# A change to a kernel

A Trainium2 kernel in raw Bass. Each change is traced through the code before it is run; then its result is given, and at the end why.

## The inputs

From the reference program:

~~~python
kernel_name = 'mk_vit_tower_d1_tok_img1024_r4_e47d9e'
~~~

The reference program's inputs, by name, type and shape:

~~~text
x: float32 [64, 3, 96, 96]
L0_tok_cls_token: float32 [1, 1, 256]
L0_tok_cls_pos_embedding: float32 [1, 1, 256]
L0_tok_ln1_g: float32 [768]
L0_tok_ln1_b: float32 [768]
L0_tok_W: float32 [768, 256]
L0_tok_bias: float32 [256]
L0_tok_ln2_g: float32 [256]
L0_tok_ln2_b: float32 [256]
L0_attn_Wqkv: float32 [256, 768]
L0_attn_bqkv: float32 [768]
L0_attn_Wout: float32 [256, 256]
L0_attn_bout: float32 [256]
L0_ffn_W1: float32 [1024, 256]
L0_ffn_b1: float32 [1024]
L0_ffn_W2: float32 [256, 1024]
L0_ffn_b2: float32 [256]
~~~

## The kernel

This version passes the check below. Parts that the changes do not touch are left out, as marked.

~~~python
from contextlib import ExitStack
import numpy as np
import concourse.bass as bass
from concourse import mybir
ALU = mybir.AluOpType
ACT = mybir.ActivationFunctionType
AX = mybir.AxisListType
F32 = mybir.dt.float32
BF16 = mybir.dt.bfloat16
B, CH, IMG, PS = 64, 3, 96, 16
HP = IMG // PS
TOK = HP * HP + 1
D = 256
NH, HD = 16, 16
F = 1024
PD = CH * PS * PS
KP = PD // 128
NT = B * TOK // 128
RL = B * TOK - 128 * NT
COLS = B * TOK
NP = B // 2
PW = 2 * TOK
K3 = 3 * TOK
SPAN = 64 + TOK
V3 = 3 * TOK
VW = HD + 1
HC = NH // 2
VROW = 2 * HC * VW
LAG = 9
HB = LAG - 2
EPS = 1e-5
MAGIC = 12582912.0
QB = 127.0
NW = F * D
def head_order():
    return [4 * r + 2 * c + e for c in range(2) for r in range(4) for e in range(2)]
def shape_constants():
    token = np.minimum(128 * np.arange(NT + 1)[None, :] + np.arange(128)[:, None], B * TOK - 1)
# ... lines 39 to 50 left out
    pe = np.zeros((128, D), np.float32)
    for r in range(K3):
        if r % TOK:
            y, x = divmod(r % TOK - 1, HP)
            ax, ay = np.float32(x) * om, np.float32(y) * om
            pe[r] = np.concatenate([np.sin(ax), np.cos(ax), np.sin(ay), np.cos(ay)])
    return np.concatenate([np.eye(128), vmask, pmask, taken, patch, ~patch, hot, pe,
                           cos.reshape(128, -1), sin.reshape(128, -1)], 1).astype(np.float32)
FTAB = 128 + NH + 2 + 2 + 2 + TOK + D
NTAB = FTAB + 2 * (NT + 1) * HD
def live(t, n):
    return not isinstance(t, int) or 0 <= t < n
def steps(eng, body, first, last, end, begin=0):
    for s in range(begin, first):
        body(s, s % 2)
    with eng.Fori(first, last - 1, 2) as s:
        body(s, 0)
        body(s + 1, 1)
    for s in range(last, end):
        body(s, s % 2)
def vit_block(nc, a, out):
    with ExitStack() as ctx:
        def sb(name, shape, dt=F32):
            return ctx.enter_context(nc.sbuf_tensor(name, shape, dt))
        def sem(name):
            return ctx.enter_context(nc.semaphore(name))
# ... lines 77 to 91 left out
        w2t = sb("w2t", [128, 8, D], BF16)
        pos_rows = sb("pos_rows", [K3, 5 * D], BF16)
        PE_ROWS, C_ROWS, QK_ROWS, O_ROWS = (0, D), (D, 2 * D), (2 * D, 4 * D), (4 * D, 5 * D)
        hot = sb("hot", [K3, COLS], BF16)
        onesf = sb("onesf", [128, 128])
        ones_c = sb("ones_c", [128, 1])
# ... lines 98 to 108 left out
        vsc = nc.dram_tensor("vsc", (COLS + 16, VROW), F32, kind="Internal").ap()
        def carve(region, layout):
            at, made = 0, []
            for shape, dt in layout:
                n = int(np.prod(shape)) // (2 if dt == BF16 else 1)
                part = region[:, at:at + n]
                at += n
# ... lines 116 to 122 left out
            assert at <= region.shape[1], (at, region.shape)
            return made
        early = qkT[:, :, :].rearrange("p m c -> p (m c)")
        w_raw, offs, brow, bhi, bres, bmid = carve(early, [
            ([KP, D], F32), ([7 * D], F32), ([2 * D], F32), ([5 * D], BF16), ([5 * D], F32), ([5 * D], BF16)])
        cls0, cls1, b2n, bfix, qko = (offs[0:K3, a * D:b * D] for a, b in ((0, 1), (1, 2), (2, 3), (3, 4), (4, 7)))
        pix = ximg[:, :, :].rearrange("p t n -> p (t n)")
        GPX = 6 * PD
# ... lines 131 to 138 left out
        ps = ctx.enter_context(nc.psum_tensor("ps", [128, 8, 512], F32))
        names = (
            "apart ld_tab ld_pe ld_rot ld_w0 ld_w1 ld_byp ld_offs ld_rows ld_g2 ld_wide ld_qk ld_v ld_o ld_f1 ld_f2 "
            "cset crow bmix b_hi b_res b_mid b_done wg_done hot_done "
            "x_stat x_aggr x_var x_rstd x_nmr x_norm x_turned x_evac y_ready pos_ready y_stat y_aggr y_var y_rstd y_mid h_ready "
            "h_stat h_aggr h_var h_rstd h_nmr h_norm h_turned h_canvas qk_ready qk_rot qk_sum qk_turned qk_canvas "
            "w_abs w_tot w_sc w_rc w_q w_done "
# ... lines 146 to 152 left out
        S = {n: sem(n) for n in names}
        ld_x = [sem(f"ld_x{t}") for t in range(NT + 1)]
        def cols(canvas, t, n):
            return canvas[:, :, bass.ds(128 * t, n)]
        def spread_row(v, n, parts=128):
            return bass.AP(v.tensor, v.offset, [[0, parts], [1, n]])
        def two(name, shape, dt=F32):
            return [sb(f"{name}{u}", shape, dt) for u in range(2)]
        xn = two("xn", [128, PD])
        xT = two("xT", [128, KP, 128])
# ... lines 163 to 169 left out
        hn = two("hn", [128, D])
        qa = two("qa", [128, 2 * D])
        qb = two("qb", [128, 2 * D])
        def rows(t):
            return RL if isinstance(t, int) and t == NT else 128
        def war(eng, s, t, behind=2):
            if not isinstance(t, int) or t >= behind:
                eng.wait_ge(S[s], t - behind + 1)
        def apart(eng, s, n):
            eng.wait_ge(s, n)
            eng.sem_inc(S["apart"], 1)
        ps_xT = bass.AP(ps, 0, [[4096, 128], [128, KP], [1, 128]])
        def ps_y(u):
            return ps[:, 2 + u, 0:D]
        ps_pos = ps[:, 4, 0:D]
        ps_hT = ps[:, 5, 0:D].rearrange("p (k c) -> p k c", k=2)
        ps_v = ps[:, 5, D:2 * D]
        def qk_bank(t):
            return 3 if t > NT - LAG + 1 and t % 2 else 6
        def ps_qk(t):
            return ps[:, qk_bank(t), :]
        ps_qkT = ps[:, 7, :].rearrange("p (k c) -> p k c", k=4)
        ps_s = bass.AP(ps, 0, [[4096, 128], [512, 4], [TOK, 4], [1, TOK]])
        ps_w = ps[:, 2, D:D + 2]
        O_AT = NH * VW
        def ps_pT(b):
            return bass.AP(ps, 512 * b, [[4096, 128], [128, 4], [64, 2], [1, TOK]])
        def ps_aT(u):
            return bass.AP(ps, 512 * (6 + u) + O_AT, [[4096, 128], [SPAN, 2], [64, 2], [1, TOK]])
        def ps_o(u):
            return ps[0:SPAN, 6 + u, 0:NH * VW].rearrange("p (h c) -> p h c", c=VW)
        def tiles_of(p):
            return (PW * p + PW - 1) // 128 + 1
        ps_z = ps[:, 0, 0:D]
        ps_nT = ps[:, 1, 0:D].rearrange("p (k c) -> p k c", k=2)
        ps_f = bass.AP(ps, 1024, [[4096, 128], [1, F]])
        ps_n2T = bass.AP(ps, 2048, [[4096, 128], [128, 8], [1, 128]])
        def ps_e(u):
            return ps[:, 6 + u, 0:D]
        block = ctx.enter_context(nc.Block())
        @block.sync
        def _(sp):
            def load_x(t):
                n = rows(t)
                sp.dma_start(ximg[0:n, t, :], a["x"][128 * t:128 * t + n, :]).then_inc(ld_x[t], 16)
            w_rows = a["W"].rearrange("(k p) n -> p k n", p=128)
            load_x(0)
            sp.dma_start(w_raw[:, 0:3, :], w_rows[:, 0:3, :]).then_inc(S["ld_w0"], 16)
            sp.dma_start(w_raw[:, 3:6, :], w_rows[:, 3:6, :]).then_inc(S["ld_w1"], 16)
            load_x(1)
            load_x(2)
            sp.wait_ge(S["ld_offs"], 16)
            load_x(3)
            sp.dma_start(offs[:, 4 * D:7 * D], spread_row(a["offsets"][4 * D:7 * D], 3 * D, 128)).then_inc(S["ld_rows"], 16)
            sp.dma_start(w_o[:], a["Wo"].rearrange("(k p) n -> p k n", p=128)).then_inc(S["ld_o"], 16)
            sp.wait_ge(S["x_norm"], 1)
            load_x(4)
            sp.dma_start(w_qk[:], a["Wqk"].rearrange("(k p) n -> p k n", p=128)).then_inc(S["ld_qk"], 16)
            sp.wait_ge(S["x_norm"], 2)
            load_x(5)
            sp.dma_start(w_v[:], a["Wv"].rearrange("(k p) n -> p k n", p=128)).then_inc(S["ld_v"], 16)
            sp.wait_ge(S["x_norm"], 3)
            load_x(6)
            sp.dma_start(tab[:, FTAB:NTAB], a["table"][:, FTAB:NTAB]).then_inc(S["ld_rot"], 16)
            sp.wait_ge(S["x_norm"], 4)
            load_x(7)
            sp.dma_start(wide[:, D:2 * D + F], spread_row(a["rows"][D:2 * D + F], D + F)).then_inc(S["ld_wide"], 16)
            for t in range(8, NT + 1):
                load_x(t)
            def store_values(t):
                n = 128 if t < NT else RL + 16
                sp.wait_ge(S["v_evac"], t + 1)
                sp.dma_start(vsc[128 * t:128 * t + n, :], vt[t % 2][0:n, :, :, :].rearrange("p e g c -> p (e g c)")
                             ).then_inc(S[f"v_stored{t % 2}"], 16)
            def load_values(p):
                if p < 4:
                    sp.wait_ge(S["v_zero"], p + 1)
                else:
                    sp.wait_ge(S["o_ready"], p - 3)
                for e in range(2):
                    src = bass.AP(vsc.tensor, PW * p * VROW + e * HC * VW,
                                  [[VROW, 48], [TOK * VROW, 2], [1, HC * VW]])
                    sp.dma_start(vb[p % 4][64 * e:64 * e + 48, :, e, :], src).then_inc(S[f"vb{p % 4}"], 16)
            sp.wait_ge(S["x_norm"], 6)
            sp.dma_start(w1[:], a["W1"].rearrange("(k p) n -> p k n", p=128)).then_inc(S["ld_f1"], 16)
            sp.dma_start(w2[:], a["W2"].rearrange("(k p) n -> p k n", p=128)).then_inc(S["ld_f2"], 16)
            for t in range(NT):
                store_values(t)
            sp.wait_ge(S["v_stored0"], 16 * (NT // 2))
            sp.wait_ge(S["v_stored1"], 16 * (NT // 2))
            for p in range(4):
                load_values(p)
            store_values(NT)
            sp.wait_ge(S["v_stored0"], 16 * (NT // 2 + 1))
            for p in range(4, NP):
                load_values(p)
            flat_out = out.rearrange("b t d -> (b t) d")
            for t in range(NT + 1):
                sp.wait_ge(S["e_out"], t + 1)
                n = rows(t)
                sp.dma_start(flat_out[128 * t:128 * t + n, :], ob[t % 2][0:n, :]).then_inc(S[f"stored{t % 2}"], 16)
            sp.wait_ge(S["stored0"], 16 * (NT // 2 + 1))
            sp.wait_ge(S["stored1"], 16 * (NT // 2))
        @block.tensor
        def _(pe):
            def patch_offset():
                pe.wait_ge(S["ld_w0"], 16)
                pe.wait_ge(S["ld_byp"], 16)
                for k in range(KP):
                    if k == 3:
                        pe.wait_ge(S["ld_w1"], 16)
                    mm = pe.matmul(ps[0:K3, 6, 0:D], bass.AP(byp, k, [[2 * KP + 2, 128], [0, K3]]), w_raw[:, k, :],
                                   start=(k == 0), stop=(k == KP - 1))
                mm.then_inc(S["crow"], 1)
            def out_offset():
                pe.wait_ge(S["ld_o"], 16)
                for k in range(2):
                    mm = pe.matmul(ps[0:K3, 7, 0:D], bass.AP(byp, 2 * KP + k, [[2 * KP + 2, 128], [0, K3]]),
                                   w_o[:, k, :], start=(k == 0), stop=(k == 1))
                mm.then_inc(S["orow"], 1)
            def add_rows(dst, t, which, only=False):
                a0, a1 = which
                return pe.matmul(dst, hot[:, bass.ds(128 * t, rows(t))], pos_rows[:, a0:a1], start=only, stop=True)
            def turn_pixels(t):
                pe.wait_ge(S["x_norm"], t + 1)
                war(pe, "x_evac", t, 1)
                n = rows(t)
                for k in range(KP):
                    mm = pe.transpose(ps_xT[:, k, 0:n], xn[t % 2][0:n, 128 * k:128 * k + 128], ident[0:n, 0:n])
                mm.then_inc(S["x_turned"], 1)
            def patch_product(t):
                pe.wait_ge(S["x_evac"], t + 1)
                war(pe, "y_mid", t)
                if t == 0:
                    pe.wait_ge(S["wg_done"], 2)
                n, dst = rows(t), ps_y(t % 2)
                for k in range(KP):
                    pe.matmul(dst[0:n, :], xT[t % 2][:, k, 0:n], w_in[:, k, :], start=(k == 0), stop=False)
                if t >= 2:
                    product_offset(t)
            def product_offset(t):
                if t >= 2:
                    pe.wait_ge(S["hot_done"], min(t, 16))
                add_rows(ps_y(t % 2)[0:rows(t), :], t, C_ROWS).then_inc(S["y_ready"], 1)
            def position_rows(t):
                war(pe, "h_ready", t, 1)
                add_rows(ps_pos[0:rows(t), :], t, PE_ROWS, only=True).then_inc(S["pos_ready"], 1)
            def value_product(t):
                pe.wait_ge(S["h_canvas"], min(t + HB - 1, NT + 1))
                war(pe, "v_evac", t, 1)
                if t == 0:
                    pe.wait_ge(S["ld_v"], 16)
                n = rows(t)
                for k in range(2):
                    mm = pe.matmul(ps_v[0:n, :], hnT[t % HB][:, k, 0:n], w_v[:, k, :], start=(k == 0), stop=(k == 1))
                mm.then_inc(S["v_ready"], 1)
            def turn_h(t):
                pe.wait_ge(S["h_norm"], t + 1)
                war(pe, "h_canvas", t, 1)
                war(pe, "v_evac", t, HB)
                n = rows(t)
                for k in range(2):
                    mm = pe.transpose(ps_hT[:, k, 0:n], hn[t % 2][0:n, 128 * k:128 * k + 128], ident[0:n, 0:n])
                mm.then_inc(S["h_turned"], 1)
            def qk_product(t):
                pe.wait_ge(S["h_canvas"], t + 1)
                war(pe, "qk_rot", t, 2 if t > NT - LAG + 1 else 1)
                if t == 0:
                    pe.wait_ge(S["ld_qk"], 16)
                    pe.wait_ge(S["b_done"], 2)
                if qk_bank(t) == 3:
                    pe.wait_ge(S["y_mid"], NT)
                n, dst = rows(t), ps_qk(t)
                for k in range(2):
                    pe.matmul(dst[0:n, :], hnT[t % HB][:, k, 0:n], w_qk[:, k, :], start=(k == 0), stop=False)
                add_rows(dst[0:n, :], t, QK_ROWS).then_inc(S["qk_ready"], 1)
            def turn_qk(t):
                pe.wait_ge(S["qk_sum"], t + 1)
                war(pe, "qk_canvas", t, 1)
                n = rows(t)
                for k in range(4):
                    mm = pe.transpose(ps_qkT[:, k, 0:n], qa[t % 2][0:n, 128 * k:128 * k + 128], ident[0:n, 0:n])
                mm.then_inc(S["qk_turned"], 1)
            def weight_total():
                pe.wait_ge(S["w_abs"], 2)
                pe.wait_ge(S["y_mid"], 13)
                pe.matmul(ps_w, onesf[:, :], wabs[:, :], start=True, stop=True).then_inc(S["w_tot"], 1)
            def early_step(s):
                turn_pixels(s)
                patch_product(s - 1)
                if s == 5:
                    out_offset()
                position_rows(s - 2)
                turn_h(s - 3)
            def patch_step(s):
                if live(s - 2, NT + 1):
                    position_rows(s - 2)
                if live(s - LAG - 2, NT + 1):
                    turn_qk(s - LAG - 2)
                if live(s - 1, NT + 1):
                    if s == 15:
                        weight_total()
                    patch_product(s - 1)
                if live(s, NT + 1):
                    turn_pixels(s)
                if live(s - LAG, NT + 1):
                    qk_product(s - LAG)
                    value_product(s - LAG)
                if live(s - 3, NT + 1):
                    turn_h(s - 3)
            pe.wait_ge(S["cset"], 1)
            for i in range(13):
                pe.matmul(ps[:, 7, 0:128], onesf[:, :], onesf[:, :], start=True, stop=True)
            patch_offset()
            pe.wait_ge(S["ld_tab"], 16)
            turn_pixels(0)
            patch_product(0)
            turn_pixels(1)
            patch_product(1)
            turn_pixels(2)
            pe.wait_ge(S["hot_done"], 1)
            pe.wait_ge(S["b_done"], 1)
            product_offset(0)
            product_offset(1)
            position_rows(0)
            for s in range(3, LAG):
                early_step(s)
            for s in range(LAG, NT + LAG + 1):
                patch_step(s)
            def scores(p):
                pe.wait_ge(S["qk_canvas"], tiles_of(p))
                war(pe, "s_sub", p, 1)
                for c in range(2):
                    for r in range(4):
                        for i in range(2):
                            at0 = PW * p + TOK * i
                            rhs = bass.AP(qkT, qkT[32 * r:32 * r + 32, 2 + c, at0:at0 + TOK].offset,
                                          [[6 * COLS, 32], [2 * COLS, 2], [1, TOK]])
                            dst = ps[64 * i:64 * i + TOK, r, 2 * TOK * c:2 * TOK * c + 2 * TOK]
                            mm = pe.matmul(dst.rearrange("p (e t) -> p e t", e=2),
                                           qkT[32 * r:32 * r + 32, c, at0:at0 + TOK], rhs, start=True, stop=True)
                mm.then_inc(S["s_ready"], 1)
            def turn_probs(p, b):
                pe.wait_ge(S["s_exp"], p + 1)
                war(pe, f"p_evac{b}", p, 1)
                for g in range(4):
                    at0 = 2 * 64 * (4 * (b - 4) + g)
                    flat = pr[p % 2][:, :, :].rearrange("p h t -> p (h t)")
                    mm = pe.transpose(ps[:, b, 128 * g:128 * g + 128], flat[:, at0:at0 + 128], ident)
                mm.then_inc(S[f"p_turned{b}"], 1)
            def turn_out(p):
                pe.wait_ge(S["o_norm"], p + 1)
                for m in range(2):
                    at0 = O_AT + SPAN * m
                    mm = pe.transpose(ps[:, 6 + p % 2, at0:at0 + SPAN], at[p % 4][0:SPAN, 128 * m:128 * m + 128],
                                      ident[0:SPAN, 0:SPAN])
                mm.then_inc(S["o_turned"], 1)
            def attend(p):
                war(pe, "o_canvas", p)
                if p < 2:
                    pe.wait_ge(S["a_init"], p + 1)
                pe.wait_ge(S["p_evac4"], p + 1)
                pe.wait_ge(S["p_evac5"], p + 1)
                pe.wait_ge(S[f"vb{p % 4}"], 32 * (p // 4 + 1))
                for g in range(HC):
                    for i in range(2):
                        rhs = vb[p % 4][:, i, :, VW * g:VW * g + VW]
                        dst = ps[64 * i:64 * i + TOK, 6 + p % 2, 2 * VW * g:2 * VW * g + 2 * VW]
                        mm = pe.matmul(dst.rearrange("p (e c) -> p e c", e=2), pT[p % 2][:, g, i, :], rhs,
                                       start=True, stop=True)
                mm.then_inc(S["o_ready"], 1)
            def attention_step(s):
                if live(s, NP):
                    scores(s)
                if live(s - 3, NP):
                    turn_out(s - 3)
                if live(s - 2, NP):
                    attend(s - 2)
                if live(s - 1, NP):
                    turn_probs(s - 1, 4)
                    turn_probs(s - 1, 5)
            pe.wait_ge(S["y_mid"], NT + 1)
            pe.wait_ge(S["qk_rot"], NT)
            attention_step(0)
            patch_step(NT + LAG + 1)
            pe.wait_ge(S["h_ready"], NT + 1)
            pe.wait_ge(S["v_evac"], NT + 1)
            attention_step(1)
            patch_step(NT + LAG + 2)
            for s in range(2, NP + 1):
                attention_step(s)
            pe.wait_ge(S["ld_o"], 16)
            pe.wait_ge(S["w_done"], 2)
            def out_product(t):
                pe.wait_ge(S["o_canvas"], min(NP, (128 * t + 127) // PW + 1))
                war(pe, "r_sum", t, 1)
                n = rows(t)
                for k in range(2):
                    pe.matmul(ps_z[0:n, :], qkT[:, k, 128 * t:128 * t + n], w_o[:, k, :], start=(k == 0), stop=False)
                add_rows(ps_z[0:n, :], t, O_ROWS).then_inc(S["z_ready"], 1)
            def turn_n(t):
                pe.wait_ge(S["r_rnd"], t + 1)
                war(pe, "n_evac", t, 1)
                n = rows(t)
                for k in range(2):
                    mm = pe.transpose(ps_nT[:, k, 0:n], hn[t % 2][0:n, 128 * k:128 * k + 128], ident[0:n, 0:n])
                mm.then_inc(S["n_turned"], 1)
            def up(t):
                pe.wait_ge(S["n_evac"], t + 1)
                war(pe, "f_sum", t, 1)
                n = rows(t)
                for j in range(2):
                    for k in range(2):
                        mm = pe.matmul(ps_f[0:n, 512 * j:512 * j + 512], nT[t % 2][:, k, 0:n],
                                       w1t[:, k, 512 * j:512 * j + 512], start=(k == 0), stop=(k == 1))
                mm.then_inc(S["f_ready"], 1)
            def turn_hidden(t):
                pe.wait_ge(S["f_rnd"], t + 1)
                war(pe, "f_evac", t, 1)
                n = rows(t)
                for k in range(8):
                    mm = pe.transpose(ps_n2T[:, k, 0:n], hd[t % 3][0:n, 128 * k:128 * k + 128], ident[0:n, 0:n])
                mm.then_inc(S["f_turned"], 1)
            def down(t):
                pe.wait_ge(S["f_evac"], t + 1)
                war(pe, "e_out", t)
                n = rows(t)
                for k in range(8):
                    mm = pe.matmul(ps_e(t % 2)[0:n, :], n2T[t % 2][:, k, 0:n], w2t[:, k, :], start=(k == 0),
                                   stop=(k == 7))
                mm.then_inc(S["e_ready"], 1)
            def ffn_step(s):
# ... lines 502 to 509 left out
                if live(s - 3, NT + 1):
                    up(s - 3)
            attention_step(NP + 1)
            ffn_step(0)
            attention_step(NP + 2)
            for s in range(1, NT + 8):
                ffn_step(s)
        @block.vector
        def _(v):
# ... lines 519 to 523 left out
            def htile(t):
                return h[:, :, :].rearrange("p t d -> p (t d)")[:, bass.ds(D * t, D)]
            def pixel_stats(t):
                v.wait_ge(ld_x[t], 16)
                n = rows(t)
                for j in range(2):
                    v.bn_stats(st[t % 2][0:n, j, :], ximg[0:n, t, PD // 2 * j:PD // 2 * (j + 1)]
                               ).then_inc(S["x_stat"], 1)
            def pixel_mean(t):
                v.wait_ge(S["x_stat"], 2 * t + 2)
                war(v, "x_nmr", t)
                n = rows(t)
                v.bn_aggr(mv[t % 2][0:n, 0, :], st[t % 2][0:n, 0:2, :]).then_inc(S["x_aggr"], 1)
            def pixel_var(t):
                v.wait_ge(S["x_aggr"], t + 1)
                war(v, "x_norm", t)
                n = rows(t)
                v.tensor_scalar(rs[t % 2][0:n, 0:1], mv[t % 2][0:n, 0, 1:2], EPS, None, ALU.add
                                ).then_inc(S["x_var"], 1)
            def y_stats(t):
                v.wait_ge(S["y_ready"], t + 1)
                n = rows(t)
                v.bn_stats(st[t % 2][0:n, 2, :], ps_y(t % 2)[0:n, :]).then_inc(S["y_stat"], 1)
            def y_mean(t):
                v.wait_ge(S["y_stat"], t + 1)
                n = rows(t)
                v.bn_aggr(mv[t % 2][0:n, 1, :], st[t % 2][0:n, 2, :]).then_inc(S["y_aggr"], 1)
            def y_var(t):
                v.wait_ge(S["y_aggr"], t + 1)
                n = rows(t)
                v.tensor_scalar(rs[t % 2][0:n, 1:2], mv[t % 2][0:n, 1, 1:2], EPS, None, ALU.add
                                ).then_inc(S["y_var"], 1)
            def y_centre(t):
                n = rows(t)
                v.scalar_tensor_tensor(out=ymid[t % 2][0:n, :], in0=ps_y(t % 2)[0:n, :], scalar=mv[t % 2][0:n, 1, 0:1],
                                       in1=g2[0:n, :], op0=ALU.subtract, op1=ALU.mult).then_inc(S["y_mid"], 1)
            def h_first(t):
                v.wait_ge(S["y_rstd"], t + 1)
                v.wait_ge(S["y_mid"], t + 1)
                v.wait_ge(S["pos_ready"], t + 1)
                n = rows(t)
                v.scalar_tensor_tensor(out=h[0:n, t, :], in0=ymid[t % 2][0:n, :], scalar=rs[t % 2][0:n, 1:2],
                                       in1=ps_pos[0:n, :], op0=ALU.mult, op1=ALU.add).then_inc(S["h_ready"], 1)
            def h_stats(t):
                v.wait_ge(S["h_ready"], t + 1)
                n = rows(t)
                v.bn_stats(st[t % 2][0:n, 3, :], h[0:n, t, :]).then_inc(S["h_stat"], 1)
            def h_mean(t):
                v.wait_ge(S["h_stat"], t + 1)
                war(v, "h_norm", t)
                n = rows(t)
                v.bn_aggr(mv[t % 2][0:n, 2, :], st[t % 2][0:n, 3, :]).then_inc(S["h_aggr"], 1)
            def h_var(t):
                v.wait_ge(S["h_aggr"], t + 1)
                n = rows(t)
                v.tensor_scalar(rs[t % 2][0:n, 2:3], mv[t % 2][0:n, 2, 1:2], EPS, None, ALU.add
                                ).then_inc(S["h_var"], 1)
            def tcol(o):
                return tab[0:K3, o:o + 1]
            def leave_out(out, part, less, src):
                return v.scalar_tensor_tensor(out=out, in0=part, scalar=tcol(taken_o + less), in1=src,
                                              op0=ALU.mult, op1=ALU.add)
            qo, py = slice(2 * D, 5 * D), slice(0, 2 * D)
# ... lines 587 to 598 left out
            v.wait_ge(S["ld_tab"], 16)
            v.wait_ge(S["ld_offs"], 16)
            v.tensor_tensor(cls0, cls0, cls1, ALU.add).then_inc(S["bmix"], 1)
            v.wait_ge(S["ld_pe"], 16)
            v.scalar_tensor_tensor(out=b2n, in0=b2n, scalar=tcol(patch_o), in1=tab[0:K3, pe_o:pe_o + D],
                                   op0=ALU.mult, op1=ALU.add).then_inc(S["bmix"], 1)
            v.wait_ge(S["bmix"], 2)
            v.scalar_tensor_tensor(out=brow[0:K3, 0:D], in0=cls0, scalar=tcol(cls_o), in1=b2n,
                                   op0=ALU.mult, op1=ALU.add).then_inc(S["bmix"], 1)
            v.wait_ge(S["crow"], 1)
            v.tensor_tensor(bfix, ps[0:K3, 6, 0:D], bfix, ALU.add).then_inc(S["bmix"], 1)
            v.wait_ge(S["bmix"], 4)
            v.tensor_scalar(brow[0:K3, D:2 * D], bfix, tcol(patch_o), None, ALU.mult).then_inc(S["bmix"], 1)
            pixel_stats(2)
            pixel_mean(2)
            pixel_var(2)
            v.wait_ge(S["b_hi"], 1)
            leave_out(bres[0:K3, py], bhi[0:K3, py], 0, brow[0:K3, :]).then_inc(S["b_res"], 1)
            v.wait_ge(S["b_mid"], 1)
            leave_out(pos_rows[:, py], bmid[0:K3, py], 1, bres[0:K3, py]).then_inc(S["b_done"], 1)
            nh = 2 * NH
            def rotate_cos(t):
                u = t % 2
                v.wait_ge(S["qk_ready"], t + 1)
                war(v, "qk_turned", t)
                n = rows(t)
                if t == 0:
                    v.wait_ge(S["ld_rot"], 16)
                cosb = bass.AP(tab, cos_o + HD * t, [[NTAB, n], [0, nh], [1, HD]])
                v.tensor_tensor(qa[u][0:n, :].rearrange("p (h d) -> p h d", d=HD),
                                ps_qk(t)[0:n, :].rearrange("p (h d) -> p h d", d=HD), cosb, ALU.mult)
            def rotate_sin(t):
                u = t % 2
                n = rows(t)
                sinb = bass.AP(tab, sin_o + HD * t, [[NTAB, n], [0, nh], [HD // 2, 2], [1, HD // 2]])
                turned = bass.AP(ps, qk_bank(t) * 512 + 1, [[4096, n], [HD, nh], [-1, 2], [2, HD // 2]])
                v.tensor_tensor(qb[u][0:n, :].rearrange("p (h a i) -> p h a i", a=2, i=HD // 2), turned, sinb,
                                ALU.mult).then_inc(S["qk_rot"], 1)
            v.wait_ge(S["ld_g2"], 16)
            def weight_scales():
                v.wait_ge(S["w_tot"], 1)
                v.tensor_scalar(wsc[:, :], ps_w, 1.0 / NW, EPS, ALU.mult, ALU.max).then_inc(S["w_sc"], 1)
                v.wait_ge(S["w_sc"], 1)
                v.reciprocal(wrc[:, :], wsc[:, :]).then_inc(S["w_rc"], 1)
            def patch_step(s):
                if live(s - 3, NT + 1):
                    h_mean(s - 3)
                if live(s - LAG - 1, NT + 1):
                    rotate_cos(s - LAG - 1)
                if live(s - 3, NT + 1):
                    h_var(s - 3)
                if live(s - LAG - 1, NT + 1):
                    rotate_sin(s - LAG - 1)
                if live(s - 2, NT + 1):
                    y_stats(s - 2)
                if s == 16:
                    weight_scales()
                if live(s + 1, NT + 1):
                    pixel_stats(s + 1)
                if live(s - 2, NT + 1):
                    y_mean(s - 2)
                if live(s + 1, NT + 1):
                    pixel_mean(s + 1)
                if live(s - 2, NT + 1):
                    y_var(s - 2)
                if live(s + 1, NT + 1):
                    pixel_var(s + 1)
                if live(s - 2, NT + 1):
                    y_centre(s - 2)
                    h_first(s - 2)
                    h_stats(s - 2)
            for s in range(2, NT + LAG + 1):
                patch_step(s)
                if s == 5:
                    v.wait_ge(S["ld_rows"], 16)
                    v.wait_ge(S["orow"], 1)
                    v.tensor_tensor(qko[:, 2 * D:3 * D], ps[0:K3, 7, 0:D], qko[:, 2 * D:3 * D], ALU.add).then_inc(S["bmix"], 1)
                if s == 6:
                    v.wait_ge(S["b_hi"], 2)
                    leave_out(bres[0:K3, qo], bhi[0:K3, qo], 0, qko).then_inc(S["b_res"], 1)
                if s == 8:
                    v.wait_ge(S["b_mid"], 2)
                    leave_out(pos_rows[:, qo], bmid[0:K3, qo], 1, bres[0:K3, qo]).then_inc(S["b_done"], 1)
            def soften(p):
                u = p % 2
                v.wait_ge(S["s_ready"], p + 1)
                v.tensor_reduce(mx[u][:, :].rearrange("p (r h) -> p r h", r=4), ps_s, AX.X, ALU.max
                                ).then_inc(S["s_max"], 1)
                v.wait_ge(S["s_max"], p + 1)
                war(v, "p_turned5", p)
                v.tensor_tensor(pr[u][:, :, 0:TOK].rearrange("p (r h) t -> p r h t", r=4), ps_s,
                                mx[u][:, :].rearrange("p (r h) -> p r h", r=4).unsqueeze(3)
                                .to_broadcast([128, 4, 4, TOK]), ALU.subtract).then_inc(S["s_sub"], 1)
            def normalise(p):
                u = p % 2
                v.wait_ge(S["o_ready"], p + 1)
                v.reciprocal(rec[u][0:SPAN, :].unsqueeze(2), ps_o(u)[:, :, HD:VW]).then_inc(S["o_rec"], 1)
                v.wait_ge(S["o_rec"], p + 1)
                war(v, "o_turned", p, 4)
                v.tensor_tensor(at[p % 4][0:SPAN, :].rearrange("p (h c) -> p h c", c=HD), ps_o(u)[:, :, 0:HD],
                                rec[u][0:SPAN, :].unsqueeze(2).to_broadcast([SPAN, NH, HD]), ALU.mult
                                ).then_inc(S["o_norm"], 1)
            def attention_step(s):
                if live(s - 3, NP):
                    normalise(s - 3)
                if live(s, NP):
                    soften(s)
            v.wait_ge(S["p_zero"], 1)
            attention_step(0)
            patch_step(NT + LAG + 1)
            v.wait_ge(S["qk_rot"], NT + 1)
            v.memset(ps[:, 6, 0:NH * VW], 1.0).then_inc(S["a_init"], 1)
            attention_step(1)
            v.wait_ge(S["qk_canvas"], NT + 1)
            v.memset(ps[:, 7, 0:NH * VW], 1.0).then_inc(S["a_init"], 1)
            for s in range(2, NP + 3):
                attention_step(s)
            def residual(t):
                v.wait_ge(S["z_ready"], t + 1)
                n = rows(t)
                v.tensor_tensor(h[0:n, t, :], ps_z[0:n, :], h[0:n, t, :], ALU.add).then_inc(S["r_sum"], 1)
            def token_stats(t):
                v.wait_ge(S["r_sum"], t + 1)
                n = rows(t)
                v.bn_stats(st[t % 2][0:n, 0, :], h[0:n, t, :]).then_inc(S["r_stat"], 1)
            def token_mean(t):
                v.wait_ge(S["r_stat"], t + 1)
                war(v, "r_norm", t)
                n = rows(t)
                v.bn_aggr(mv[t % 2][0:n, 3, :], st[t % 2][0:n, 0, :]).then_inc(S["r_aggr"], 1)
            def token_var(t):
                v.wait_ge(S["r_aggr"], t + 1)
                n = rows(t)
                v.tensor_scalar(rs[t % 2][0:n, 3:4], mv[t % 2][0:n, 3, 1:2], EPS, None, ALU.add
                                ).then_inc(S["r_var"], 1)
            def largest(x, c, src, t, before):
                v.wait_ge(S[before], t + 1)
                n = rows(t)
                v.tensor_reduce(sc[t % 8][0:n, c:c + 1], src[0:n, :], AX.X, ALU.max, apply_absolute_value=True
                                ).then_inc(S[f"{x}_amax"], 1)
            def step_size(x, c, t):
                v.wait_ge(S[f"{x}_amax"], t + 1)
                n = rows(t)
                v.tensor_scalar(sc[t % 8][0:n, c + 1:c + 2], sc[t % 8][0:n, c:c + 1], EPS, 1.0 / QB, ALU.max,
                                ALU.mult).then_inc(S[f"{x}_xs"], 1)
            def steps_per_unit(x, c, t):
                v.wait_ge(S[f"{x}_xs"], t + 1)
                n = rows(t)
                v.reciprocal(sc[t % 8][0:n, c + 2:c + 3], sc[t % 8][0:n, c + 1:c + 2]).then_inc(S[f"{x}_rc"], 1)
            def hidden_sum(t):
                if t == 0:
                    v.wait_ge(S["ld_wide"], 16)
                v.wait_ge(S["f_ready"], t + 1)
                v.wait_ge(S["r_dsc"], t + 1)
                war(v, "f_turned", t, 3)
                n = rows(t)
                v.scalar_tensor_tensor(out=hd[t % 3][0:n, :], in0=ps_f[0:n, :], scalar=sc[t % 8][0:n, 3:4],
                                       in1=fb1[0:n, :], op0=ALU.mult, op1=ALU.add).then_inc(S["f_sum"], 1)
            def finish(t):
                u = t % 2
                v.wait_ge(S["e_ready"], t + 1)
                v.wait_ge(S["r_bias"], t + 1)
                v.wait_ge(S["f_dsc"], t + 1)
                if t >= 2:
                    v.wait_ge(S[f"stored{u}"], 8 * (t - u))
                n = rows(t)
                v.scalar_tensor_tensor(out=ob[u][0:n, :], in0=ps_e(u)[0:n, :], scalar=sc[t % 8][0:n, 7:8],
                                       in1=h[0:n, t, :], op0=ALU.mult, op1=ALU.add).then_inc(S["e_out"], 1)
# ... lines 767 to 779 left out
                if live(s - 5, NT + 1):
                    steps_per_unit("f", 4, s - 5)
                if live(s - 4, NT + 1):
                    hidden_sum(s - 4)
                if live(s - 1, NT + 1):
                    token_var(s - 1)
                if live(s - 2, NT + 1):
                    largest("r", 0, hn[(s - 2) % 2], s - 2, "r_norm")
                if live(s, NT + 1):
                    residual(s)
                if live(s - 2, NT + 1):
                    step_size("r", 0, s - 2)
            for s in range(NT + 10):
                ffn_step(s)
        @block.scalar
        def _(act):
            act.dma_start(byp[:], a["by_partition"]).then_inc(S["ld_byp"], 16)
            act.dma_start(tab[:, 0:pe_o], a["table"][:, 0:pe_o]).then_inc(S["ld_tab"], 16)
            act.dma_start(offs[0:K3, 0:4 * D], spread_row(a["offsets"][0:4 * D], 4 * D, K3)).then_inc(S["ld_offs"], 16)
            act.dma_start(tab[:, pe_o:FTAB], a["table"][:, pe_o:FTAB]).then_inc(S["ld_pe"], 16)
            act.dma_start(wide[:, 0:D], spread_row(a["rows"][0:D], D)).then_inc(S["ld_g2"], 16)
            act.preload_act_table(ACT.Exp)
            def pixels_normal(t):
                act.wait_ge(ld_x[t], 16)
                act.wait_ge(S["x_nmr"], t + 1)
                war(act, "x_turned", t)
                n = rows(t)
                act.activation(xn[t % 2][0:n, :], ximg[0:n, t, :], ACT.Identity, bias=nmr[t % 2][0:n, 0:1],
                               scale=rs[t % 2][0:n, 0:1]).then_inc(S["x_norm"], 1)
            def pixels_out(t):
                act.wait_ge(S["x_turned"], t + 1)
                war(act, "y_ready", t)
                n = rows(t)
                act.activation(xT[t % 2][:, :, 0:n], ps_xT[:, :, 0:n], ACT.Copy).then_inc(S["x_evac"], 1)
            def h_normal(t):
                act.wait_ge(S["h_nmr"], t + 1)
                war(act, "h_turned", t)
                n = rows(t)
                act.activation(hn[t % 2][0:n, :], h[0:n, t, :], ACT.Identity, bias=nmr[t % 2][0:n, 1:2],
                               scale=rs[t % 2][0:n, 2:3]).then_inc(S["h_norm"], 1)
            def h_out(t):
                act.wait_ge(S["h_turned"], t + 1)
                war(act, "v_ready", t, HB)
                n = rows(t)
                act.activation(hnT[t % HB][:, :, 0:n], ps_hT[:, :, 0:n], ACT.Copy).then_inc(S["h_canvas"], 1)
            def values_out(t):
                act.wait_ge(S["v_ready"], t + 1)
                act.wait_ge(S["h_turned"], min(t + HB, NT + 1))
                if t < 2:
                    act.wait_ge(S["v_ones"], 1)
                else:
                    act.wait_ge(S[f"v_stored{t % 2}"], 16 * (t // 2))
                n = rows(t)
# ... lines 833 to 835 left out
            def qk_out(t):
# ... lines 837 to 845 left out
                ins.then_inc(S["qk_canvas"], 1)
            def patch_step(s):
                if live(s, NT + 1):
                    pixels_normal(s)
                if live(s - 4, NT + 1):
                    h_out(s - 4)
                if live(s - LAG - 1, NT + 1):
                    values_out(s - LAG - 1)
                if live(s - 3, NT + 1):
                    h_normal(s - 3)
                if live(s - LAG - 2, NT + 1):
                    qk_out(s - LAG - 2)
                if live(s, NT + 1):
                    pixels_out(s)
            pixels_normal(0)
            pixels_normal(1)
            pixels_out(0)
            qo, py = slice(2 * D, 5 * D), slice(0, 2 * D)
            act.wait_ge(S["bmix"], 5)
            act.activation(bhi[0:K3, py], brow[0:K3, :], ACT.Copy).then_inc(S["b_hi"], 1)
            act.wait_ge(S["b_res"], 1)
            act.activation(bmid[0:K3, py], bres[0:K3, py], ACT.Copy).then_inc(S["b_mid"], 1)
            pixels_normal(2)
            pixels_out(1)
            pixels_out(2)
            for s in range(3, NT + LAG + 2):
                patch_step(s)
                if s == 5:
                    act.wait_ge(S["bmix"], 6)
                    act.activation(bhi[0:K3, qo], qko, ACT.Copy).then_inc(S["b_hi"], 1)
                if s == 7:
                    act.wait_ge(S["b_res"], 2)
                    act.activation(bmid[0:K3, qo], bres[0:K3, qo], ACT.Copy).then_inc(S["b_mid"], 1)
                if s == 11:
                    act.wait_ge(S["ld_f1"], 16)
                    act.activation(w1t[:, :, :], w1[:, :, :], ACT.Abs, accum_out=wabs[:, 0:1]).then_inc(S["w_abs"], 1)
                if s == 13:
                    act.wait_ge(S["ld_f2"], 16)
                    act.activation(w2t[:, :, :], w2[:, :, :], ACT.Abs, accum_out=wabs[:, 1:2]).then_inc(S["w_abs"], 1)
            def attended_out(p):
                act.wait_ge(S["o_turned"], p + 1)
                at0 = PW * p
                act.activation(qkT[:, 0:2, at0:at0 + PW].rearrange("p m (i t) -> p m i t", i=2), ps_aT(p % 2), ACT.Copy
                               ).then_inc(S["o_canvas"], 1)
            def probs_out(p, b):
                act.wait_ge(S[f"p_turned{b}"], p + 1)
                war(act, "o_ready", p)
                g0 = 4 * (b - 4)
                act.activation(pT[p % 2][:, g0:g0 + 4, :, :], ps_pT(b), ACT.Copy).then_inc(S[f"p_evac{b}"], 1)
            def exponentials(p):
                act.wait_ge(S["s_sub"], p + 1)
                x = pr[p % 2][:, :, 0:TOK]
                act.activation(x, x, ACT.Exp, scale=HD ** -0.5).then_inc(S["s_exp"], 1)
            def attention_step(s):
                if live(s - 3, NP):
                    attended_out(s - 3)
                if live(s - 1, NP):
                    probs_out(s - 1, 4)
                    probs_out(s - 1, 5)
                if live(s, NP):
                    exponentials(s)
            attention_step(0)
            patch_step(NT + LAG + 2)
            for s in range(1, NP + 3):
                attention_step(s)
            act.preload_act_table(ACT.Gelu)
            act.wait_ge(S["m_set"], 1)
            def tokens_rounded(t):
                act.wait_ge(S["r_rc"], t + 1)
                n = rows(t)
                act.activation(hn[t % 2][0:n, :], hn[t % 2][0:n, :], ACT.Identity, bias=magic[0:n, :],
                               scale=sc[t % 8][0:n, 2:3]).then_inc(S["r_rnd"], 1)
            def n_out(t):
                act.wait_ge(S["n_turned"], t + 1)
                war(act, "f_ready", t)
                n = rows(t)
                act.activation(nT[t % 2][:, :, 0:n], ps_nT[:, :, 0:n], ACT.Identity, bias=less_magic[:, :]
                               ).then_inc(S["n_evac"], 1)
            def gelu(t):
                act.wait_ge(S["f_sum"], t + 1)
                n = rows(t)
                act.activation(hd[t % 3][0:n, :], hd[t % 3][0:n, :], ACT.Gelu).then_inc(S["f_gelu"], 1)
            def hidden_rounded(t):
                act.wait_ge(S["f_rc"], t + 1)
                n = rows(t)
                act.activation(hd[t % 3][0:n, :], hd[t % 3][0:n, :], ACT.Identity, bias=magic[0:n, :],
                               scale=sc[t % 8][0:n, 6:7]).then_inc(S["f_rnd"], 1)
            def hidden_out(t):
                act.wait_ge(S["f_turned"], t + 1)
                war(act, "e_ready", t)
                n = rows(t)
                act.activation(n2T[t % 2][:, :, 0:n], ps_n2T[:, :, 0:n], ACT.Identity, bias=less_magic[:, :]
                               ).then_inc(S["f_evac"], 1)
# ... lines 939 to 952 left out
        def _(pool):
            pool.wait_ge(S["cset"], 2)
            def inverse_root(i, t, u, ready, done):
                pool.wait_ge(S[ready], t + 1)
                n = rows(t)
                pool.tensor_tensor(rs[u][0:n, i:i + 1], rs[u][0:n, i:i + 1], nhalf[0:n, :], ALU.pow
                                   ).then_inc(S[done], 1)
            def add_rotated(t):
                u = t % 2
                pool.wait_ge(S["qk_rot"], t + 1)
                n = rows(t)
                pool.tensor_tensor(qa[u][0:n, :], qa[u][0:n, :], qb[u][0:n, :], ALU.add).then_inc(S["qk_sum"], 1)
            def shift(i, c, t, ready, done):
                pool.wait_ge(S[ready], t + 1)
                n = rows(t)
                pool.tensor_scalar(nmr[t % 2][0:n, i:i + 1], mv[t % 2][0:n, c, 0:1], rs[t % 2][0:n, c:c + 1], -1.0,
                                   ALU.mult, ALU.mult).then_inc(S[done], 1)
            def patch_step(s):
                if live(s - 3, NT + 1):
                    inverse_root(2, s - 3, (s - 3) % 2, "h_var", "h_rstd")
                    shift(1, 2, s - 3, "h_rstd", "h_nmr")
                if live(s - LAG - 1, NT + 1):
                    add_rotated(s - LAG - 1)
                if live(s - 2, NT + 1):
                    inverse_root(1, s - 2, s % 2, "y_var", "y_rstd")
                if live(s + 1, NT + 1):
                    inverse_root(0, s + 1, (s + 1) % 2, "x_var", "x_rstd")
                    shift(0, 0, s + 1, "x_rstd", "x_nmr")
            def hot_columns(b0, b1):
                pool.tensor_scalar(hot[:, TOK * b0:TOK * b1].rearrange("p (b t) -> p b t", t=TOK),
                                   bass.AP(tab, hot_o, [[NTAB, K3], [0, b1 - b0], [1, TOK]]), 1.0, None, ALU.mult
                                   ).then_inc(S["hot_done"], 1)
            for t in range(2):
# ... lines 986 to 991 left out
            for s in range(2, NT + 3):
                if s <= 16:
                    hot_columns(4 * s - 1, min(B, 4 * s + 3))
                if s == 6:
                    for u in range(2):
                        ins = pool.memset(vt[u][:, :, :, :], 1.0)
                    ins.then_inc(S["v_ones"], 1)
                patch_step(s)
            pool.wait_ge(S["x_norm"], NT)
            for u in range(4):
                pool.memset(vb[u][:, :, :, :], 0.0).then_inc(S["v_zero"], 1)
                patch_step(NT + 3 + u)
            for u in range(2):
                ins = pool.memset(pr[u][:, :, TOK:64], 0.0)
            ins.then_inc(S["p_zero"], 1)
            for s in range(NT + 7, NT + LAG + 2):
                patch_step(s)
            def ternary(i, wf, wt):
                pool.wait_ge(S["w_rc"], 1)
                pool.tensor_scalar(wf[:, :, :], wf[:, :, :], wrc[:, i:i + 1], MAGIC, ALU.mult, ALU.add
                                   ).then_inc(S["w_q"], 1)
                pool.wait_ge(S["w_q"], 2 * i + 1)
                pool.tensor_scalar(wf[:, :, :], wf[:, :, :], -MAGIC, 1.0, ALU.add, ALU.mult).then_inc(S["w_q"], 1)
                pool.wait_ge(S["w_q"], 2 * i + 2)
                pool.tensor_scalar(wt[:, :, :], wf[:, :, :], 1.0, -1.0, ALU.min, ALU.max).then_inc(S["w_done"], 1)
            ternary(0, w1, w1t)
            ternary(1, w2, w2t)
            pool.wait_ge(S["ld_wide"], 16)
            def add_down_offset(t):
                pool.wait_ge(S["r_norm"], t + 1)
                n = rows(t)
                pool.tensor_tensor(h[0:n, t, :], h[0:n, t, :], fb2[0:n, :], ALU.add).then_inc(S["r_bias"], 1)
            def token_shift(t):
                pool.wait_ge(S["r_rstd"], t + 1)
                war(pool, "r_norm", t)
                n = rows(t)
                pool.tensor_scalar(nms[t % 2][0:n, :], mv[t % 2][0:n, 3, 0:1], rs[t % 2][0:n, 3:4], -1.0,
                                   ALU.mult, ALU.mult).then_inc(S["r_nmr"], 1)
            def tokens_normal(t):
                pool.wait_ge(S["r_nmr"], t + 1)
                war(pool, "n_turned", t)
                n = rows(t)
                pool.tensor_scalar(hn[t % 2][0:n, :], h[0:n, t, :], rs[t % 2][0:n, 3:4], nms[t % 2][0:n, :],
                                   ALU.mult, ALU.add).then_inc(S["r_norm"], 1)
            def rescale(x, c, i, t):
                pool.wait_ge(S[f"{x}_xs"], t + 1)
                n = rows(t)
                pool.tensor_scalar(sc[t % 8][0:n, c + 3:c + 4], sc[t % 8][0:n, c + 1:c + 2], wsc[0:n, i:i + 1], 1.0,
                                   ALU.mult, ALU.mult).then_inc(S[f"{x}_dsc"], 1)
# ... lines 1041 to 1055 left out
_IN = (("x", (B * TOK, PD)), ("table", (128, NTAB)), ("W", (PD, D)),
       ("by_partition", (128, 2 * KP + 2)), ("offsets", (7 * D,)), ("rows", (2 * D + F,)),
       ("Wqk", (D, 2 * D)), ("Wv", (D, D)), ("Wo", (D, D)), ("W1", (D, F)), ("W2", (F, D)))
def kernel(x, L0_tok_cls_token, L0_tok_cls_pos_embedding, L0_tok_ln1_g, L0_tok_ln1_b, L0_tok_W, L0_tok_bias,
# ... lines 1060 to 1064 left out
    def by_partition(v):
        return np.asarray(v).reshape(-1, 128).T
    def qk_columns(v):
        v = np.asarray(v)
        lead = v.shape[:-1]
        heads = v.reshape(lead + (3, NH, HD))[..., 0:2, :, :]
        return heads[..., head_order(), :].reshape(lead + (2 * D,))
# ... lines 1072 to 1087 left out
    for name, shape in _IN:
        feed[f"in_{name}"] = np.ascontiguousarray(arrays[name])
        args[name] = nc.dram_tensor(f"in_{name}", shape, _mybir.dt.float32, kind="ExternalInput").ap()
    out = nc.dram_tensor("out", (B, TOK, D), _mybir.dt.float32, kind="ExternalOutput").ap()
# ... lines 1092 to 1095 left out
~~~

## The check

Each version is built for the chip and then run in the instruction-level simulator with its race detector on. The run must end, and the outputs must be finite and agree with the reference within bounds. A version can fail by a data race, a semaphore race, a deadlock, NaN or inf, wrong values, a read of memory that it has not written, or a refusal by the build. The simulator fills memory that was never written with NaN and refuses most reads of bytes that still belong to an earlier tile.

## Change 1, to the kernel above

~~~diff
--- before.py
+++ after.py
@@ -185,7 +185,7 @@
         ps_hT = ps[:, 5, 0:D].rearrange("p (k c) -> p k c", k=2)
         ps_v = ps[:, 5, D:2 * D]
         def qk_bank(t):
-            return 3 if t > NT - LAG + 1 and t % 2 else 6
+            return 4 if t > NT - LAG + 1 and t % 2 else 6
         def ps_qk(t):
             return ps[:, qk_bank(t), :]
         ps_qkT = ps[:, 7, :].rearrange("p (k c) -> p k c", k=4)
@@ -220,7 +220,7 @@
             load_x(2)
             sp.wait_ge(S["ld_offs"], 16)
             load_x(3)
-            sp.dma_start(offs[:, 4 * D:7 * D], spread_row(a["offsets"][4 * D:7 * D], 3 * D, 128)).then_inc(S["ld_rows"], 16)
+            sp.dma_start(offs[0:112, 4 * D:7 * D], spread_row(a["offsets"][4 * D:7 * D], 3 * D, 112)).then_inc(S["ld_rows"], 16)
             sp.dma_start(w_o[:], a["Wo"].rearrange("(k p) n -> p k n", p=128)).then_inc(S["ld_o"], 16)
             sp.wait_ge(S["x_norm"], 1)
             load_x(4)
@@ -337,8 +337,8 @@
                 if t == 0:
                     pe.wait_ge(S["ld_qk"], 16)
                     pe.wait_ge(S["b_done"], 2)
-                if qk_bank(t) == 3:
-                    pe.wait_ge(S["y_mid"], NT)
+                if qk_bank(t) == 4:
+                    pe.wait_ge(S["h_ready"], min(NT + 1, t + LAG - 1))
                 n, dst = rows(t), ps_qk(t)
                 for k in range(2):
                     pe.matmul(dst[0:n, :], hnT[t % HB][:, k, 0:n], w_qk[:, k, :], start=(k == 0), stop=False)
@@ -394,7 +394,7 @@
             position_rows(0)
             for s in range(3, LAG):
                 early_step(s)
-            for s in range(LAG, NT + LAG + 1):
+            for s in range(LAG, NT + LAG - 1):
                 patch_step(s)
             def scores(p):
                 pe.wait_ge(S["qk_canvas"], tiles_of(p))
@@ -449,13 +449,23 @@
                     turn_probs(s - 1, 4)
                     turn_probs(s - 1, 5)
             pe.wait_ge(S["y_mid"], NT + 1)
+            scores(0)
+            patch_step(NT + LAG - 1)
+            patch_step(NT + LAG)
+            scores(1)
+            patch_step(NT + LAG + 1)
             pe.wait_ge(S["qk_rot"], NT)
-            attention_step(0)
-            patch_step(NT + LAG + 1)
             pe.wait_ge(S["h_ready"], NT + 1)
             pe.wait_ge(S["v_evac"], NT + 1)
-            attention_step(1)
+            turn_probs(0, 4)
+            turn_probs(0, 5)
+            scores(2)
             patch_step(NT + LAG + 2)
+            attend(0)
+            turn_probs(1, 4)
+            turn_probs(1, 5)
+            for s in range(3, NP + 1):
+                attention_step(s)
             for s in range(2, NP + 1):
                 attention_step(s)
             pe.wait_ge(S["ld_o"], 16)
@@ -667,7 +677,7 @@
                     y_centre(s - 2)
                     h_first(s - 2)
                     h_stats(s - 2)
-            for s in range(2, NT + LAG + 1):
+            for s in range(2, NT + LAG):
                 patch_step(s)
                 if s == 5:
                     v.wait_ge(S["ld_rows"], 16)
@@ -705,12 +715,16 @@
                     soften(s)
             v.wait_ge(S["p_zero"], 1)
             attention_step(0)
+            patch_step(NT + LAG)
+            attention_step(1)
             patch_step(NT + LAG + 1)
             v.wait_ge(S["qk_rot"], NT + 1)
             v.memset(ps[:, 6, 0:NH * VW], 1.0).then_inc(S["a_init"], 1)
-            attention_step(1)
+            attention_step(2)
             v.wait_ge(S["qk_canvas"], NT + 1)
             v.memset(ps[:, 7, 0:NH * VW], 1.0).then_inc(S["a_init"], 1)
+            for s in range(3, NP + 3):
+                attention_step(s)
             for s in range(2, NP + 3):
                 attention_step(s)
             def residual(t):
@@ -795,7 +809,7 @@
         def _(act):
             act.dma_start(byp[:], a["by_partition"]).then_inc(S["ld_byp"], 16)
             act.dma_start(tab[:, 0:pe_o], a["table"][:, 0:pe_o]).then_inc(S["ld_tab"], 16)
-            act.dma_start(offs[0:K3, 0:4 * D], spread_row(a["offsets"][0:4 * D], 4 * D, K3)).then_inc(S["ld_offs"], 16)
+            act.dma_start(offs[0:112, 0:4 * D], spread_row(a["offsets"][0:4 * D], 4 * D, 112)).then_inc(S["ld_offs"], 16)
             act.dma_start(tab[:, pe_o:FTAB], a["table"][:, pe_o:FTAB]).then_inc(S["ld_pe"], 16)
             act.dma_start(wide[:, 0:D], spread_row(a["rows"][0:D], D)).then_inc(S["ld_g2"], 16)
             act.preload_act_table(ACT.Exp)
@@ -868,7 +882,7 @@
             pixels_normal(2)
             pixels_out(1)
             pixels_out(2)
-            for s in range(3, NT + LAG + 2):
+            for s in range(3, NT + LAG + 1):
                 patch_step(s)
                 if s == 5:
                     act.wait_ge(S["bmix"], 6)
@@ -905,8 +919,10 @@
                 if live(s, NP):
                     exponentials(s)
             attention_step(0)
+            patch_step(NT + LAG + 1)
+            attention_step(1)
             patch_step(NT + LAG + 2)
-            for s in range(1, NP + 3):
+            for s in range(2, NP + 3):
                 attention_step(s)
             act.preload_act_table(ACT.Gelu)
             act.wait_ge(S["m_set"], 1)
~~~

### Trace

1. Hunks, with TOK = 37, PW = 74, NT = 18, RL = 64, NP = 32, K3 = 111, LAG = 9, HB = 7.
- `qk_bank`: odd t > 10 (11, 13, 15, 17) moves from PSUM bank 3 to bank 4, shared with `ps_pos` and `turn_probs(p, 4)`.
- `ld_rows` DMA: `offs` partitions 128 → 112.
- `qk_product`: on bank 4 waits `h_ready >= min(19, t + 8)`.
- PE patch loop ends at s = 26 instead of 28.
- PE tail: `scores(0..2)`, `patch_step(26..29)`, `turn_probs`, `attend(0)`, then a new loop `range(3, NP + 1)`. The old loop `range(2, NP + 1)` stays as a context line.
- DVE patch loop ends at s = 26; `patch_step(27)` and `(28)` are interleaved with `attention_step(0..2)`; new loop `range(3, NP + 3)`; the old loop `range(2, NP + 3)` stays.
- `ld_offs` DMA: partitions 111 → 112.
- ACT patch loop ends at s = 27; `patch_step(28)`, `(29)` interleaved; one loop from 2.

Correction on PE: `range(LAG, NT + LAG - 1)` is range(9, 26), so the loop ends at s = 25. ACT `range(3, 28)` ends at 27.

2. DMA partitions. Readers use `offs[0:K3, ...]`, rows 0..110, and both loads write rows 0..111. Every row read is written.

3. Bank 4 against `ps_pos`. Does a qk product overwrite position rows still unread? `qk_product(11)` is at s = 20 and waits `h_ready >= 19`. On PE, `position_rows(18)` comes first in the same step and raises `pos_ready` to 19. DVE `h_first(18)` in its `patch_step(20)` needs that count. Before it DVE does `rotate_cos(10)`, which needs `qk_ready >= 11` from PE s = 19. No cycle forms. For t = 13, 15, 17 the minimum is also 19, and no position rows follow. Reuse of bank 4 by t + 2 is closed by `war(pe, "qk_rot", t, 2)`: t = 13 waits `qk_rot >= 12`, which covers the rotation of tile 11. `turn_probs(0, 4)` follows `qk_rot >= 18`, which covers tile 17.

4. `scores(0)` early. It writes banks 0..3 after `y_mid >= 19` and `qk_canvas >= tiles_of(0) = 1`. `y_mid` 19 covers the readers of banks 2 and 3. It also follows `x_evac` 19 through `patch_product(18)`, so banks 0 and 1 are free. `weight_scales` at s = 16 precedes `y_centre(18)` on DVE, so `ps_w` has been read. Bank 3 no longer carries qk data.

5. Order in the tail.
- PE: `scores(0)`; step 26 (`turn_qk(15)`, `qk_product(17)`, `value_product(17)`); step 27 (`turn_qk(16)`, products 18); `scores(1)`, which needs `s_sub >= 1`.
- DVE: step 26 rotates tile 16, which needs `qk_ready` 17 (PE s = 25) and `qk_turned >= 15` (PE s = 25). Then `soften(0)`, rotate 17 (needs PE step 26), `soften(1)`, rotate 18 (needs `qk_turned >= 17`, PE step 27).
- PE `turn_qk(16)` needs `qk_sum` 17 and `qk_canvas` 16. ACT step 26 gives `qk_out(15)`. PE `turn_qk(17)` needs `qk_canvas` 17 from ACT step 27.
- PE waits `v_evac >= 19`. ACT `values_out(18)` is in step 28, after `exponentials(0)`, and needs `v_stored0 >= 144`, which SP stores after `v_evac` 17.
- `soften(2)` waits `p_turned5 >= 1`, given by `turn_probs(0, 5)` before `scores(2)`.
- `attend(0)` needs `a_init` 1 (DVE after `qk_rot` 19) and `p_evac4/5 >= 1`. ACT `attention_step(1)` gives those after step 28, whose `qk_out(17)` needs PE step 28, already issued.
- `turn_qk(18)` needs `qk_sum` 19 and `qk_canvas` 18, both produced without later PE work.

No cycle appears. The bodies of `qk_out` and `values_out` are partly left out.

6. First loop. PE s = 3: `scores(3)`, `turn_out(0)`, `attend(1)`, `turn_probs(2)`. This matches the old pattern, with `attend(0)` and `turn_probs(1)` placed by hand. The last trip s = 32 does `turn_out(29)`, `attend(30)`, `turn_probs(31)`. At that point `s_ready` = 32, `p_turned4/5` = 32, `o_ready` = 31, `o_turned` = 30. PE has passed `p_evac4 >= 31` and `s_sub >= 31`, and through `s_exp >= 32` it knows `soften(31)` finished.

7. Second PE loop, s = 2. Could it hang before any access goes wrong?
- `scores(2)` waits `qk_canvas >= 2` and `s_sub >= 2`, both long met. It rewrites banks 0..3, whose last reader `soften(31)` is ordered before through `s_exp >= 32`. It reads `qkT` blocks c = 0, 1 at columns 148..221, which `attended_out(2)` has overwritten; that write is ordered through `o_canvas`. It raises `s_ready` to 33.
- `attend(0)` again waits `p_evac4 >= 1`, `vb0 >= 32`, `a_init >= 1`, all stale. It writes bank 6, columns 0..271. The previous content is `attend(30)`, read by DVE `normalise(30)`. PE has waited only for `o_norm >= 30`, which covers `normalise(29)`. `normalise(30)` runs at DVE s = 33 after `o_ready >= 31`. Nothing orders its read of `ps_o(0)` against this write.
- The repeated `attend(0)` raises `o_ready` to 32, releasing `normalise(31)` on bank 7 although `attend(31)` has not run.
- `turn_probs(1, 4)` waits `p_evac4 >= 1` and overwrites bank 4 while ACT `probs_out(31, 4)`, released by `p_turned4` 32, reads it. No wait covers that read.

All waits in the loop are `wait_ge` on counts already passed, so PE does not block. The Trainium skill page "PSUM — Partial Sum Buffer" states that two engines on one bank and quadrant at once collide, with wrong data.

8. Is a semaphore fault met earlier? The extra `s_ready` increment to 33 is the first new event. DVE has already passed its wait for 32. Its repeated `soften(2)` waits `s_ready >= 3`, a value fixed by a single incrementer in program order. All increments of these semaphores come from one engine each, so each waited value is reached by one definite instruction. The wait for `o_ready >= 32` is met by the wrong instruction, but by a definite one. The fault shows as unordered memory accesses.

9. Second DVE loop. `soften(2)` reads banks 0..3 with a stale wait while PE repeats `scores(3)` and later ones there. It also rewrites `pr` with no new Exp, since ACT runs its loop once. This is a further race, and the values would be wrong too.

10. Weighing. The bank move, the DMA sizes and the interleaved tail close on printed waits. The leftover loops on PE and DVE repeat attention with satisfied waits. The first fault met should be the repeated `attend(0)` writing bank 6 unordered with `normalise(30)`, followed by bank 4 against `probs_out(31, 4)`. Both lack an ordering edge on every schedule, and both come ahead of wrong values. The forecast is a data race on PSUM.

Verdict before the run: it fails with a data race (chance of passing: 2 in 100).

### Result

The version failed with a data race.

~~~text
PsumBankConflict: PSUM bank conflict (core 0): PE WRITE(ps) and the earlier DVE READ(ps) both use PSUM bank 6, partitions 0-31, and nothing orders them: the earlier instruction is DVE instruction #417 and engine PE is only synchronized with DVE instructions through #415.
Prior Instruction I-5967 : DVE TensorTensor wait:S[o_turned]>=27 out=[dt.float32@ximg_set+9184:[[14592, 101], [1, 256]]] in=[dt.float32@ps_set+3072:[[4096, 101], [17, 16], [1, 16]], dt.float32@ximg_set+6240:[[14592, 101], [1, 16], [0, 16]]] op=AluOpType.mult  update:S[o_norm]++1
Current Instruction I-2742 :  PE Matmult wait:S[vb0]>=32 out=[dt.float32@ps_set+3072:[[4096, 37], [1, 34]]] in=[dt.float32@ximg_set+9696:[[14592, 128], [136, 2], [1, 17]], dt.float32@ximg_set+5632:[[14592, 128], [1, 37]]] start_tensor_calc=True stop_tensor_calc=True tile_size=(128, 64) tile_position=(0, 0) 
~~~

## Trying a fix

Step 7 found this fault. DVE #417, waiting `o_turned` >= 27 = 30 - 4 + 1, is `normalise(30)`. The PE Matmult waiting `vb0` >= 32 into bank 6 is the repeated `attend(0)`. The kept old loops on PE and DVE must go.

~~~diff
--- before.py
+++ after.py
@@ -467,6 +467,4 @@
             for s in range(3, NP + 1):
                 attention_step(s)
-            for s in range(2, NP + 1):
-                attention_step(s)
             pe.wait_ge(S["ld_o"], 16)
             pe.wait_ge(S["w_done"], 2)
@@ -726,6 +724,4 @@
             for s in range(3, NP + 3):
                 attention_step(s)
-            for s in range(2, NP + 3):
-                attention_step(s)
             def residual(t):
                 v.wait_ge(S["z_ready"], t + 1)
~~~

Each pair then runs once: PE has `scores(0)` to `scores(2)`, `attend(0)` and `turn_probs` of 0 and 1 by hand, the rest from the loop at 3; DVE covers 0 to 34. The counts `s_ready`, `o_ready` and `o_norm` end at 32 again, and the handover to `out_product` is as before the change. The remaining risk is a carved region in left-out lines or a fault in the feed-forward part, which the first run may not have reached; both look unlikely. Chance of passing: 94 in 100.

The patched version passed the check.

The run confirms that the leftover loops were the fault and that the rest of the change builds and passes with them gone; it did not run on a chip. The patch cures the fault: each pair's attention is issued once on PE and DVE, and the change gives up nothing it set out to do. One detail above is incomplete: on PE the loop at 3 ends with `turn_out(29)` and `attend(30)`; `turn_out(30)`, `attend(31)` and `turn_out(31)` come from the unchanged `attention_step(NP + 1)` and `attention_step(NP + 2)` after it. The DVE deletion was not run alone. Neither the bank move nor the 112-row loads were run apart from the rest.

## Why change 1 failed

The rule, from the message and the Trainium skill page "PSUM — Partial Sum Buffer": two engines using one bank and quadrant must be ordered by a semaphore.

Before the change, `war(pe, "o_canvas", p)` guarded the reuse of banks 6 and 7, since `o_canvas >= p - 1` follows `normalise(p - 2)`. That holds only while p rises through the run: for p = 0, `war` emits no wait. A chip would be harmed (not run): the banks can collide.

The trace in hindsight. Step 7 decided it, down to the pair of accesses and the count that PE had waited for.

Step 1 has one false number left uncorrected, "instead of 28": the old `range(LAG, NT + LAG + 1)` ended at s = 27. Its "26" was corrected to 25 within the step.

Step 5 rested partly on the left-out bodies of `qk_out` and `values_out`. The patched version keeps the changes traced in steps 2 to 6, and its pass settles them in the simulator only. The further races of steps 7 and 9 (bank 4 against `probs_out(31, 4)`, repeated `soften`) were not reported, and the patched version does not have them.

To carry over. When a diff peels trips off a loop and adds a new loop header, check whether the old loop still stands in the context lines. With absolute `wait_ge` counts a repeated trip passes every wait whose count has already been reached, so compare each of its accesses, not only the first, with the earlier accesses to the same buffer or bank. Here the first write, by `scores(2)`, was still ordered; the write by `attend(0)` was not.
